# A change to a kernel

A Trainium2 kernel in raw Bass. Each change is traced through the code before it is run; then its result is given, and at the end why.

## The inputs

From the reference program:

~~~python
kernel_name = 'mk_rec_standalone_d1_rec_r8_1b6151'
~~~

The reference program's inputs, by name, type and shape:

~~~text
r_user_dense: float32 [1024, 25]
r_user_id: int32 [1024]
r_item_id: int32 [1024]
r_item_category: int32 [1024]
r_item_dur_bkt: int32 [1024]
r_item_dense: float32 [1024, 3]
r_history_seq: int32 [1024, 200]
L0_rec_user_W: float32 [25000, 64]
L0_rec_item_W: float32 [62500, 64]
L0_rec_cat_W: float32 [1000, 16]
L0_rec_dur_W: float32 [20, 8]
L0_rec_hist_W: float32 [62501, 64]
L0_rec_aW0: float32 [256, 64]
L0_rec_ab0: float32 [64]
L0_rec_aW1: float32 [64, 32]
L0_rec_ab1: float32 [32]
L0_rec_aW2: float32 [32, 1]
L0_rec_ab2: float32 [1]
L0_rec_mW0: float32 [244, 256]
L0_rec_mb0: float32 [256]
L0_rec_mW1: float32 [256, 128]
L0_rec_mb1: float32 [128]
L0_rec_mW2: float32 [128, 1]
L0_rec_mb2: float32 [1]
~~~

## The kernel

This version passes the check below. Parts that the changes do not touch are left out, as marked.

~~~python
from contextlib import ExitStack
import concourse.bass as bass
from concourse import mybir
ACT = mybir.ActivationFunctionType
ALU = mybir.AluOpType
AX = mybir.AxisListType
F32 = mybir.dt.float32
I32 = mybir.dt.int32
U32 = mybir.dt.uint32
def build_recommender(
    nc, user_dense, user_id, item_id, item_category, item_dur_bkt, item_dense, history_seq,
    user_W, item_W, cat_W, dur_W, hist_W, aW0, ab0, aW1, ab1, aW2, ab2,
    mW0, mb0, mW1, mb1, mW2, mb2, out,
):
    P = 128
    BATCH, HISTORY = history_seq.shape
    TILES = BATCH // P
    D = hist_W.shape[1]
    LAST = hist_W.shape[0] - 1
    LAST_KEY = float(-LAST)
    A0, A1 = aW0.shape[1], aW1.shape[1]
    UNIT = 8
    SLOTS = 2
    HALF = UNIT // 2
    N = HALF * P
    BLOCK = SLOTS * UNIT
    BLOCKS = -(-HISTORY // BLOCK)
    COLS = BLOCKS * BLOCK
    HEAD = 4
    LEAST = (HEAD - 1) * BLOCK
    REST_GROUP = 3
    REST_GROUPS = -(-(BLOCKS - HEAD) // REST_GROUP)
    REST_START = HEAD * BLOCK
    STARTS = BLOCK // HALF + 1
    DIGIT = 16
    C_DIM, DUR_DIM = cat_W.shape[1], dur_W.shape[1]
    UD, ID = user_dense.shape[1], item_dense.shape[1]
    X_UD = 2 * D
    X_ID = X_UD + UD
    X_POOL = X_ID + ID
    X_DIM = X_POOL + D
    X_IDS = X_DIM
    M0, M1 = mW0.shape[1], mW1.shape[1]
    X_HI = X_DIM - P
    CD_AT = -(-X_HI // 32) * 32
    CD = C_DIM + DUR_DIM
    X_K = CD_AT + CD
    LAG = 2
    CAT_CHUNKS = -(-cat_W.shape[0] // P)
    CHUNKS = CAT_CHUNKS + 1
    MASKED = -1000000000.0
    def per_row(ap):
        if len(ap.shape) == 1:
            return ap.rearrange("(p t) -> p t", t=TILES)
        return ap.rearrange("(p t) n -> p t n", t=TILES)
    ctx = ExitStack()
    with ctx:
        def sb(name, shape, dt=F32):
            return ctx.enter_context(nc.sbuf_tensor(name, shape, dt))
        def bank(name):
            return ctx.enter_context(nc.psum_tensor(name, [P, N], F32))
        def sem(name):
            return ctx.enter_context(nc.semaphore(name))
        def slot_sems(name):
            return [sem(f"{name}_{s}") for s in range(SLOTS)]
# ... lines 66 to 83 left out
        rank = sb("rank", [P, TILES])
        row_of = sb("row_of", [P, TILES + LAG + 2, TILES])
        ids_picked = sb("ids_picked", [P, 4, TILES])
        counts_picked = sb("counts_picked", [P, TILES])
# ... lines 88 to 122 left out
        SCORE_COLS = 2 * COLS + UNIT
# ... lines 124 to 137 left out
        pooled = sb("pooled", [P, D])
        x_slots = sb("x_slots", [P, TILES + LAG, 2 * D + 2])
        x = x_slots[:, LAG:, :]
        x_rows = sb("x_rows", [P, TILES, D + UD + ID])
        x_now = sb("x_now", [P, X_DIM + 2])
# ... lines 143 to 152 left out
        neg_mbias2 = sb("neg_mbias2", [P, 1])
        z_slots = sb("z_slots", [P, TILES + LAG])
        z = z_slots[:, LAG:]
        scores_out = sb("scores_out", [P, TILES])
        itemT = one_hot[0:D, 0:TILES, :].rearrange("d t p -> d (t p)")
# ... lines 158 to 164 left out
        p_misc, p_misc2 = bank("p_misc"), bank("p_misc2")
# ... lines 166 to 169 left out
        user_ids_loaded = sem("user_ids_loaded")
        ids_loaded = sem("ids_loaded")
        history_loaded = sem("history_loaded")
        attention_weights_loaded = sem("attention_weights_loaded")
# ... lines 174 to 183 left out
        needed_ready = sem("needed_ready")
        order_step = sem("order_step")
        pick_step = sem("pick_step")
        features_picked = sem("features_picked")
# ... lines 188 to 237 left out
        history_pooled = sem("history_pooled")
        x_taken = sem("x_taken")
        diagonals_ready = sem("diagonals_ready")
        x_transposed = sem("x_transposed")
        xT_copied = sem("xT_copied")
        one_hot_ready = sem("one_hot_ready")
        cd_summed = sem("cd_summed")
        cd_copied = sem("cd_copied")
        last_x_transposed = sem("last_x_transposed")
# ... lines 247 to 258 left out
        def blocks_of(columns):
            return (columns + (BLOCK - 1)) >> 4
        block_registers = {}
        def block_at(eng, group, n):
            eng.reg_mov(block_registers[eng], eng.snap(group * REST_GROUP + n + HEAD))
            return eng.snap(block_registers[eng], min_val=HEAD, max_val=BLOCKS - 1)
        def item_of(t):
            return x_slots[:, bass.ds(t + LAG, 1), 0:D]
        def columns_of(eng, t):
            return eng.value_load(needed[0:1, bass.ds(t, 1)], min_val=0, max_val=HISTORY)
        def load_passing(eng, name):
            tiles_passing = [eng.alloc_register(f"{name}_tiles_passing_{n}") for n in range(STARTS)]
            packed_tiles = eng.value_load(packed[0:1, 0:1], min_val=0, max_val=DIGIT ** STARTS - 1)
            for n in range(STARTS):
                eng.reg_mov(tiles_passing[n], eng.snap((packed_tiles >> (4 * n)) & (DIGIT - 1)))
            return tiles_passing
        MLP_LOADS = 16 * (12 + M0 // P)
        ATTENTION_LOADS = 16 * 14
        @block.sync
        def _(sp):
            sp.dma_start(ids[:, 1, :], per_row(user_id)).then_inc(user_ids_loaded, 16)
            sp.dma_start(history[:, :, :], per_row(history_seq)).then_inc(history_loaded, 16)
            sp.wait_ge(mlp_cleared, 1)
            full = cat_W.shape[0] // P
            for dst, src in (
                (cd_rows[:, 0:full, 0:C_DIM], cat_W[0:full * P, :].rearrange("(c p) n -> p c n", p=P)),
                (cd_rows[0:cat_W.shape[0] - full * P, full, 0:C_DIM], cat_W[full * P:, :]),
                (cd_rows[0:dur_W.shape[0], CAT_CHUNKS, C_DIM:CD], dur_W),
                (mw0_lo[:, :], mW0[0:P, :]), (mw0_hi[0:X_HI, :], mW0[P + CD:, :]), (mw0_hi[CD_AT:X_K, :], mW0[P:P + CD, :]),
                (mw1[:, :, :], mW1.rearrange("(c p) n -> p c n", p=P)), (mw2[:, :], mW2),
# ... lines 289 to 305 left out
            def gathered(b, s, columns):
                sp.reg_add(landed_count[b][s], landed_count[b][s], 16 * columns)
            def pass_on(b, s):
                sp.wait_ge(landed[b][s], landed_count[b][s])
                sp.sem_inc(rows_ready[s], 1)
            def pass_on_block(b):
                for s in range(SLOTS):
                    gathered(b, s, UNIT)
                    pass_on(b, s)
            def fill(g, s, start):
                sp.wait_ge(hist_kept[s], g)
                sp.wait_ge(transposed_hi[s], g)
                sp.sem_inc(sp_passed, 1)
                sp.dma_start(feat[:, (HEAD - 1) & 1, s, start:UNIT, 0:D],
                             last_row[:, :].unsqueeze(1).broadcast_to([P, UNIT - start, D])).then_inc(filled[s], 16)
                sp.reg_add(filled_count[s], filled_count[s], 16)
                sp.wait_ge(filled[s], filled_count[s])
                sp.sem_inc(sp_passed, 1)
# ... lines 324 to 357 left out
        def _(pool):
# ... lines 359 to 378 left out
            for t in range(TILES):
                pool.indirect_dma_start(
                    x[:, t, 0:D], None, item_W,
                    bass.IndirectOffsetOnAxis(ap=ids_clamped[:, 0, t:t + 1], axis=0),
                ).then_inc(items_landed, 16)
            def buffers_free(s, count):
                pool.wait_ge(hist_kept[s], count)
                pool.wait_ge(transposed_hi[s], count)
                pool.sem_inc(pool_passed, 1)
            def gather(b, s, columns, index):
                for k in columns:
                    pool.indirect_dma_start(
                        feat[:, b, s, k, 0:D], None, hist_W,
                        bass.IndirectOffsetOnAxis(ap=index[:, s * UNIT + k:s * UNIT + k + 1], axis=0),
                    ).then_inc(landed[b][s], 16)
# ... lines 394 to 402 left out
            with pool.Fori(0, TILES) as t:
# ... lines 404 to 407 left out
                for v in range(HEAD - 1):
                    pool.wait_ge(index_ready[v], t + 1)
                    for s in range(SLOTS):
                        buffers_free(s, before + late if v == 0 else before + v)
                        gather(v & 1, s, range(UNIT), index_head[:, v, :])
                pool.reg_mov(after_odd, 1)
# ... lines 414 to 444 left out
        def _(act):
            for n, table_ids in ((0, item_id), (2, item_category), (3, item_dur_bkt)):
                act.dma_start(ids[:, n, :], per_row(table_ids)).then_inc(ids_loaded, 16)
            for counted in (*hist_kept, *copied_lo, *copied_hi, *relu0_done, *relu1_done, *scored,
                            x_taken, xT_copied, m0_ready, m1_ready, z_ready):
                act.sem_inc(counted, 1)
            for counted in hist_kept:
# ... lines 452 to 483 left out
            nc.scalar.activation(h1[:, 1, :], p_h1[0:2 * A1, :], ACT.Relu, bias=b1[:, :]).then_inc(last_relu1, 1)
            act.wait_ge(users_landed, 16 * TILES)
            act.wait_ge(items_landed, 16 * TILES)
            act.wait_ge(needed_ready, 1)
            block_registers[act] = act.alloc_register("act_block")
            base = act.alloc_register("act_blocks")
            act.reg_mov(base, 1)
            late_at = act.alloc_register("act_late_scores")
            act.reg_mov(late_at, 2 * COLS)
            def relu1(s, g):
                act.wait_ge(layer2_done[s], g)
                act.wait_ge(layer1_done[s], g + 1)
                nc.scalar.activation(h1[:, s, :], p_h1[0:2 * A1, :], ACT.Relu, bias=b1[:, :]).then_inc(relu1_done[s], 1)
            def put_scores(s, g, at):
                act.wait_ge(layer2_done[s], g + 1)
                nc.scalar.activation(scores[:, bass.ds(at, UNIT)], p_score[:, s * UNIT:(s + 1) * UNIT], ACT.Identity,
                                     bias=b2[:, :]).then_inc(scored[s], 1)
            def exponentials(t):
                act.wait_ge(max_ready, t + 1)
                nc.scalar.activation(expd[:, :], tile_scores[:, :], ACT.Exp,
                                     bias=neg_max[:, :], accum_out=exp_sum[:, :]).then_inc(exp_ready, 1)
            def act_unit(t, v, g, s, b, between=lambda: None):
                act.wait_ge(rows_ready[s], g)
                nc.scalar.activation(
                    hist[:, bass.ds(t & 1, 1), bass.ds(v * BLOCK + s * UNIT, UNIT), :].rearrange("p a c d -> p (a c) d"),
                    feat[:, b, s, :, 0:D], ACT.Copy).then_inc(hist_kept[s], 1)
                act.wait_ge(transposed_lo[s], g + 1)
                nc.scalar.activation(featT[:, s, 0:N], p_lo[:, :], ACT.Copy).then_inc(copied_lo[s], 1)
                act.wait_ge(transposed_hi[s], g + 2)
                nc.scalar.activation(featT[:, s, N:2 * N], p_hi[:, :], ACT.Copy).then_inc(copied_hi[s], 1)
                relu1(1 - s, g)
                between()
                act.wait_ge(item_added[s], g + 1)
                nc.scalar.activation(h0[:, s, :], h0[:, s, :], ACT.Relu).then_inc(relu0_done[s], 1)
                if s == 0:
                    put_scores(1, g, act.snap(late_at, min_val=0, max_val=SCORE_COLS - UNIT))
                else:
                    put_scores(0, g, (t & 1) * COLS + v * BLOCK)
                    act.reg_mov(late_at, act.snap((t & 1) * COLS + v * BLOCK + UNIT))
            def take_x(t):
                if isinstance(t, int) and t == TILES:
                    act.wait_ge(history_pooled, t + 1)
                act.wait_ge(x_transposed, t + 1)
                nc.scalar.activation(x_now[:, D:2 * D].unsqueeze(1), x_slots[:, bass.ds(t, 1), 0:D], ACT.Copy)
                if isinstance(t, int) and t > TILES:
                    nc.scalar.activation(x_now[:, X_DIM:], x_slots[:, t, 2 * D:], ACT.Copy).then_inc(x_taken, 1)
                else:
                    nc.scalar.activation(x_now[:, X_POOL:].unsqueeze(1), x_slots[:, bass.ds(t, 1), D:], ACT.Copy).then_inc(x_taken, 1)
                act.wait_ge(x_taken, t + 2)
                act.sem_inc(act_passed, 1)
                for n in range(2):
                    ins = nc.scalar.activation(ids_diagonal[:, n, :], identity[:, :], ACT.Copy,
                                               scale=x_now[:, X_IDS + n:X_IDS + n + 1])
                ins.then_inc(diagonals_ready, 1)
            def copy_xT(t):
                act.wait_ge(m0_summed, t + 1)
                act.wait_ge(x_transposed, t + 2)
                last = nc.scalar.activation(xT_lo[:, :], p_xT[0], ACT.Copy)
                if not (isinstance(t, int) and t > TILES):
                    last = nc.scalar.activation(xT_hi[0:X_HI, :], p_xT[1][0:X_HI, :], ACT.Copy)
                last.then_inc(xT_copied, 1)
            def copy_cd(t):
                act.wait_ge(cd_summed, t + 2)
                nc.scalar.activation(xT_hi[CD_AT:X_K, :], p_cd, ACT.Copy).then_inc(cd_copied, 1)
            def copy_last_xT():
                act.wait_ge(last_x_transposed, 1)
                nc.scalar.activation(xT_hi[0:X_HI, :], p_xT[1][0:X_HI, :], ACT.Copy).then_inc(last_xT_copied, 1)
            def relu_m0(t):
                act.wait_ge(m1_summed, t + 1)
                act.wait_ge(m0_summed, t + 2)
                for m in range(M0 // P):
                    ins = nc.scalar.activation(m0[:, m, :], p_m0[:, m * P:(m + 1) * P], ACT.Relu, bias=mbias0[:, m:m + 1])
                ins.then_inc(m0_ready, 1)
            def relu_m1(t):
                act.wait_ge(m2_summed, t + 1)
                act.wait_ge(m1_summed, t + 2)
                nc.scalar.activation(m1[:, :], p_m1, ACT.Relu, bias=mbias1[:, :]).then_inc(m1_ready, 1)
            def put_z(t):
                act.wait_ge(m2_summed, t + 2)
                nc.scalar.activation(z_slots[:, bass.ds(t, 1)], p_z, ACT.Copy).then_inc(z_ready, 1)
            mlp_steps = {(0, 0): take_x, (0, 1): copy_xT, (1, 0): copy_cd, (1, 1): relu_m0, (2, 0): relu_m1, (2, 1): put_z}
            with act.Fori(0, TILES) as t:
                columns = columns_of(act, t + 1)
                before = act.snap(base, min_val=1, max_val=TILES * BLOCKS + 1)
                act.wait_ge(history_pooled, t + 1)
                act.sem_inc(act_passed, 1)
                act.wait_ge(scores_reset, t + 1)
                act.sem_inc(act_passed, 1)
                for v in range(HEAD - 1):
                    for s in range(SLOTS):
                        act_unit(t, v, before + v, s, v & 1, (lambda: exponentials(t)) if (v, s) == (0, 1) else (lambda: None))
                        if (v, s) in mlp_steps:
                            mlp_steps[v, s](t)
                with act.If(columns > LEAST):
                    for s in range(SLOTS):
                        act_unit(t, HEAD - 1, before + (HEAD - 1), s, (HEAD - 1) & 1)
                    with act.If(columns > REST_START):
                        with act.Fori(0, REST_GROUPS) as group:
                            with act.If(columns > group * (REST_GROUP * BLOCK) + REST_START):
                                with act.Fori(0, REST_GROUP) as n:
                                    with act.If(columns > (group * REST_GROUP + n) * BLOCK + REST_START):
                                        v = block_at(act, group, n)
                                        for s in range(SLOTS):
                                            act_unit(t, v, before + v, s, 0)
                act.reg_add(base, base, act.snap(blocks_of(columns)))
            g = act.snap(base, min_val=1, max_val=TILES * BLOCKS + 1)
            relu1(1, g)
            put_scores(1, g, act.snap(late_at, min_val=0, max_val=SCORE_COLS - UNIT))
            exponentials(TILES)
            for position in sorted(mlp_steps):
                mlp_steps[position](TILES)
                if mlp_steps[position] == copy_xT:
                    take_x(TILES + 1)
            copy_xT(TILES + 1)
            copy_cd(TILES + 1)
# ... lines 599 to 602 left out
            act.wait_ge(sigmoid_step, 1)
            act.wait_ge(z_ready, TILES + LAG + 1)
            nc.scalar.activation(z, z, ACT.Exp, scale=-1.0, bias=neg_mbias2[:, :]).then_inc(exp_z, 1)
        @block.tensor
        def _(pe):
            for counted in (*transposed_lo, *transposed_hi, *layer0_done, *layer1_done, *layer2_done,
                            x_transposed, cd_summed, m0_summed, m1_summed, m2_summed):
                pe.sem_inc(counted, 1)
            for counted in transposed_hi:
                pe.sem_inc(counted, 1)
            pe.wait_ge(identity_step, 2)
            pe.wait_ge(order_step, 8)
            nc.tensor.transpose(p_misc[0:TILES, 0:P], counts_picked[:, :], identity[:, :]).then_inc(counts_transposed, 1)
            pe.wait_ge(counts_step, 2)
# ... lines 617 to 643 left out
                last = nc.tensor.matmul(p_score[:, k:UNIT:HALF], h1[:, 1, k * P:(k + 1) * P], w2[:, :],
                                        start=True, stop=True)
            last.then_inc(last_l2, 1)
            pe.wait_ge(last_scored, 1)
            pe.wait_ge(mlp_loaded, MLP_LOADS)
            pe.wait_ge(needed_ready, 1)
            block_registers[pe] = pe.alloc_register("pe_block")
            base = pe.alloc_register("pe_blocks")
            pe.reg_mov(base, 1)
            def layer1(s, g):
                pe.wait_ge(relu1_done[1 - s], g if s == 1 else g + 1)
                pe.wait_ge(relu0_done[s], g if s == 1 else g + 1)
                nc.tensor.matmul(p_h1[0:2 * A1, :], w1[:, :], h0[:, s, :], start=True, stop=True).then_inc(layer1_done[s], 1)
            def layer2(s, g):
                pe.wait_ge(scored[s], g)
                pe.wait_ge(relu1_done[s], g + 1)
                for k in range(HALF):
                    last = nc.tensor.matmul(p_score[:, s * UNIT + k:(s + 1) * UNIT:HALF],
                                            h1[:, s, k * P:(k + 1) * P], w2[:, :], start=True, stop=True)
                last.then_inc(layer2_done[s], 1)
            def pe_unit(g, s, b):
                pe.wait_ge(product_ready[s], g + 1)
                pe.wait_ge(copied_lo[1 - s], g + s)
                for k in range(HALF):
                    last = nc.tensor.transpose(p_lo[:, k * P:(k + 1) * P], feat[:, b, s, k, :], identity[:, :])
                last.then_inc(transposed_lo[s], 1)
                pe.wait_ge(copied_hi[1 - s], g + s)
                for k in range(HALF):
                    last = nc.tensor.transpose(p_hi[:, k * P:(k + 1) * P], feat[:, b, s, HALF + k, :], identity[:, :])
                last.then_inc(transposed_hi[s], 1)
                layer1(1 - s, g)
                pe.wait_ge(item_added[s], g)
                pe.wait_ge(copied_lo[s], g + 1)
                nc.tensor.matmul(p_h0[s][0:A0, :], w0[:, :], featT[:, s, 0:N], start=True, stop=True)
                pe.wait_ge(copied_hi[s], g + 1)
                nc.tensor.matmul(p_h0[s][A0:2 * A0, :], w0[:, :], featT[:, s, N:2 * N],
                                 start=True, stop=True).then_inc(layer0_done[s], 1)
                layer2(1 - s, g)
            def transpose_x(t):
                pe.wait_ge(one_hot_ready, t + 1)
                pe.wait_ge(xT_copied, t + 1)
                pe.wait_ge(features_picked, t + 1)
                pe.wait_ge(diagonals_ready, t + 1)
                nc.tensor.transpose(p_xT[0], x_now[:, 0:P], identity[:, :])
                if not (isinstance(t, int) and t > TILES):
                    nc.tensor.transpose(p_xT[1][0:X_HI, :], x_now[:, P:X_DIM], identity[:, :])
                for n in range(2):
                    last = nc.tensor.matmul(p_ids[:, n * P:(n + 1) * P], ones[:, :], ids_diagonal[:, n, :],
                                            start=True, stop=True)
                last.then_inc(x_transposed, 1)
            def sum_cd(t):
                pe.wait_ge(z_ready, t + 1)
                pe.wait_ge(one_hot_ready, t + 2)
                for c in range(CHUNKS):
                    last = nc.tensor.matmul(p_cd, cd_rows[:, c, :], one_hot[:, c, :], start=(c == 0), stop=(c == CHUNKS - 1))
                last.then_inc(cd_summed, 1)
            def transpose_last_x():
                pe.wait_ge(history_pooled, TILES + LAG)
                nc.tensor.transpose(p_xT[1][0:X_HI, :], x_now[:, P:X_DIM], identity[:, :]).then_inc(last_x_transposed, 1)
                pe.wait_ge(last_xT_copied, 1)
            def sum_m0(t):
                pe.wait_ge(m0_ready, t + 1)
                pe.wait_ge(xT_copied, t + 2)
                pe.wait_ge(cd_copied, t + 1)
                for m in range(M0 // P):
                    nc.tensor.matmul(p_m0[:, m * P:(m + 1) * P], mw0_lo[:, m * P:(m + 1) * P], xT_lo[:, :],
                                     start=True, stop=False)
                    last = nc.tensor.matmul(p_m0[:, m * P:(m + 1) * P], mw0_hi[:, m * P:(m + 1) * P], xT_hi[:, :],
                                            start=False, stop=True)
                last.then_inc(m0_summed, 1)
            def sum_m1(t):
                pe.wait_ge(m1_ready, t + 1)
                pe.wait_ge(m0_ready, t + 2)
                for m in range(M0 // P):
                    last = nc.tensor.matmul(p_m1, mw1[:, m, :], m0[:, m, :], start=(m == 0), stop=(m == M0 // P - 1))
                last.then_inc(m1_summed, 1)
            def sum_m2(t):
                pe.wait_ge(m1_ready, t + 2)
                nc.tensor.matmul(p_z, m1[:, :], mw2[:, :], start=True, stop=True).then_inc(m2_summed, 1)
            mlp_steps = {(0, 1): transpose_x, (1, 0): sum_cd, (1, 1): sum_m0, (2, 0): sum_m1, (2, 1): sum_m2}
            with pe.Fori(0, TILES) as t:
                columns = columns_of(pe, t + 1)
                before = pe.snap(base, min_val=1, max_val=TILES * BLOCKS + 1)
                for v in range(HEAD - 1):
                    for s in range(SLOTS):
                        pe_unit(before + v, s, v & 1)
                        if (v, s) in mlp_steps:
                            mlp_steps[v, s](t)
                with pe.If(columns > LEAST):
                    for s in range(SLOTS):
                        pe_unit(before + (HEAD - 1), s, (HEAD - 1) & 1)
                    with pe.If(columns > REST_START):
                        with pe.Fori(0, REST_GROUPS) as group:
                            with pe.If(columns > group * (REST_GROUP * BLOCK) + REST_START):
                                with pe.Fori(0, REST_GROUP) as n:
                                    with pe.If(columns > (group * REST_GROUP + n) * BLOCK + REST_START):
                                        for s in range(SLOTS):
                                            pe_unit(before + block_at(pe, group, n), s, 0)
                pe.reg_add(base, base, pe.snap(blocks_of(columns)))
            g = pe.snap(base, min_val=1, max_val=TILES * BLOCKS + 1)
            layer1(1, g)
            layer2(1, g)
            for position in sorted(mlp_steps):
                mlp_steps[position](TILES)
            transpose_x(TILES + 1)
            sum_cd(TILES + 1)
            transpose_last_x()
            sum_m0(TILES + 1)
            sum_m1(TILES + 1)
            sum_m2(TILES + 1)
        @block.vector
        def _(dve):
            for counted in (*product_ready, *item_added, block_sorted, history_pooled):
                dve.sem_inc(counted, 1)
            dve.sem_inc(sort_step, 4)
            dve.sem_inc(one_hot_ready, 1)
            dve.sem_inc(pool_step, 3)
            for never_written, value in ((ones, 1.0), (masked, MASKED), (own_exp, 0.0), (pooled, 0.0), (scores, 0.0),
                                         (xT_hi, 0.0)):
                nc.vector.memset(never_written[:, :], value).then_inc(cleared, 1)
            nc.vector.memset(x_slots[:, 0:LAG, :], 0.0).then_inc(cleared, 1)
            for n in range(STARTS):
                last = nc.vector.memset(digits[:, n:n + 1], float(DIGIT ** n))
            last.then_inc(cleared, 1)
            nc.vector.memset(row_of[:, :, :], 0.0).then_inc(cleared, 1)
            def clamp_ids(tables, step):
                for n, table in tables:
                    last = nc.vector.tensor_scalar(ids_f[:, n, :], ids[:, n, :], 0.0, float(table.shape[0]), ALU.is_lt, ALU.mult)
                last.then_inc(clamp_step, 1)
                dve.wait_ge(clamp_step, step + 1)
                for n, table in tables:
                    last = nc.vector.tensor_tensor(ids_f[:, n, :], ids_f[:, n, :], ids[:, n, :], ALU.add)
                last.then_inc(clamp_step, 1)
                dve.wait_ge(clamp_step, step + 2)
                for n, table in tables:
                    last = nc.vector.tensor_scalar(ids_clamped[:, 1, :] if n == 1 else ids_f[:, n, :], ids_f[:, n, :], 0.0,
                                                   float(table.shape[0] - 1), ALU.max, ALU.min)
                return last
            dve.wait_ge(user_ids_loaded, 16)
            clamp_ids([(1, user_W)], 0).then_inc(ids_step, 1)
            dve.wait_ge(ids_loaded, 16 * 3)
            clamp_ids([(0, item_W), (2, cat_W), (3, dur_W)], 2).then_inc(order_step, 1)
            nc.vector.memset(needed[:, 0:TILES + 1], 0)
            nc.vector.memset(needed[:, TILES + 1:TILES + 3], LEAST).then_inc(keys_step, 2)
            dve.wait_ge(numbers_step, 4)
            nc.vector.tensor_copy(row_numbers[:, :], row_numbers_i[:, :])
            nc.vector.tensor_copy(half_starts[:, :], half_starts_i[:, :])
            nc.vector.tensor_copy(numbers[:, :, :], numbers_i[:, :, :]).then_inc(order_step, 1)
            dve.wait_ge(history_loaded, 16)
            nc.vector.tensor_scalar(wrapped[:, :, :], history[:, :, :], 0.0, float(LAST + 1), ALU.is_lt,
                                    ALU.mult).then_inc(keys_step, 1)
            dve.wait_ge(keys_step, 3)
            nc.vector.tensor_tensor(wrapped[:, :, :], wrapped[:, :, :], history[:, :, :], ALU.add).then_inc(keys_step, 1)
            dve.wait_ge(keys_step, 4)
            nc.vector.tensor_scalar(wrapped[:, :, :], wrapped[:, :, :], 0.0, float(LAST), ALU.max,
                                    ALU.min).then_inc(keys_step, 1)
            dve.wait_ge(keys_step, 5)
            nc.vector.scalar_tensor_tensor(out=keys[:, 0:TILES, :], in0=history[:, :, :], scalar=0.0,
                                           in1=wrapped[:, :, :], op0=ALU.is_equal, op1=ALU.subtract).then_inc(keys_step, 1)
            dve.wait_ge(keys_step, 6)
            for t in range(TILES):
                last = nc.vector.tensor_scalar(wrapped[:, t, :], keys[:, t, :], LAST_KEY, 0.0, ALU.is_gt, ALU.add,
                                               accum_out=counts[:, t:t + 1])
            last.then_inc(counts_step, 1)
            dve.wait_ge(order_step, 2)
            dve.wait_ge(counts_step, 1)
            nc.vector.scalar_tensor_tensor(out=rank_by[:, :], in0=counts[:, :], scalar=float(TILES), in1=numbers[:, 0, :],
                                           op0=ALU.mult, op1=ALU.add).then_inc(order_step, 1)
            dve.wait_ge(order_step, 3)
            by_row = [P, TILES, TILES]
            nc.vector.tensor_tensor(beats[:, :, :], rank_by[:, :].unsqueeze(1).broadcast_to(by_row),
                                    rank_by[:, :].unsqueeze(2).broadcast_to(by_row), ALU.is_gt).then_inc(order_step, 1)
            dve.wait_ge(order_step, 4)
            nc.vector.tensor_reduce(rank[:, :], beats[:, :, :], op=ALU.add, axis=AX.X).then_inc(order_step, 1)
            dve.wait_ge(order_step, 5)
            dve.wait_ge(cleared, 9)
            nc.vector.tensor_tensor(row_of[:, LAG:LAG + TILES, :], rank[:, :].unsqueeze(1).broadcast_to(by_row),
                                    numbers[:, 1, :].unsqueeze(2).broadcast_to(by_row), ALU.is_equal).then_inc(order_step, 1)
            dve.wait_ge(order_step, 6)
            tile_rows = row_of[:, LAG:LAG + TILES, :]
            id_products = picked_flat[:, 0:4 * TILES * TILES].rearrange("p (n t r) -> p n t r", n=4, t=TILES)
            count_products = picked_flat[:, 4 * TILES * TILES:5 * TILES * TILES].rearrange("p (t r) -> p t r", t=TILES)
            nc.vector.tensor_tensor(id_products, ids_f[:, :, :].unsqueeze(2).broadcast_to([P, 4, TILES, TILES]),
                                    tile_rows.unsqueeze(1).broadcast_to([P, 4, TILES, TILES]), ALU.mult)
            nc.vector.tensor_tensor(count_products, counts[:, :].unsqueeze(1).broadcast_to(by_row), tile_rows,
                                    ALU.mult).then_inc(order_step, 1)
            dve.wait_ge(order_step, 7)
            nc.vector.tensor_reduce(ids_picked[:, :, :], id_products, op=ALU.add, axis=AX.X)
            nc.vector.tensor_reduce(counts_picked[:, :], count_products, op=ALU.add, axis=AX.X).then_inc(order_step, 1)
            dve.wait_ge(order_step, 8)
            nc.vector.tensor_copy(ids_clamped[:, 0, :], ids_picked[:, 0, :]).then_inc(ids_step, 1)
            for n in range(2):
                nc.vector.tensor_copy(x[:, :, 2 * D + n], ids_picked[:, 2 + n, :])
            def pick_keys(t):
                return nc.vector.tensor_tensor(picked, keys[:, :, :],
                                               row_of[:, bass.ds(t + LAG, 1), :].rearrange("p a r -> p (a r)").unsqueeze(2)
                                               .broadcast_to([P, TILES, HISTORY]), ALU.mult)
            def sum_keys(destination):
                return nc.vector.tensor_reduce(destination, picked.rearrange("p r c -> p c r"), op=ALU.add, axis=AX.X)
            def load_keys():
                return nc.vector.tensor_copy(unsorted[:, :], keys_next[:, :])
            def pick_features(t, picks):
                dve.wait_ge(x_transposed, t + 1)
                dve.wait_ge(pick_step, picks)
                dve.sem_inc(dve_passed, 1)
                products = picked_flat[:, 0:TILES * (D + UD + ID)].rearrange("p (r c) -> p r c", r=TILES)
                nc.vector.tensor_tensor(products, x_rows[:, :, :],
                                        row_of[:, bass.ds(t, 1), :].rearrange("p a r -> p (a r)").unsqueeze(2)
                                        .broadcast_to([P, TILES, D + UD + ID]), ALU.mult).then_inc(pick_step, 1)
                dve.wait_ge(pick_step, picks + 1)
                for destination, source in ((x_now[:, 0:D], products[:, :, 0:D]), (x_now[:, X_UD:X_POOL], products[:, :, D:])):
                    last = nc.vector.tensor_reduce(destination, source.rearrange("p r c -> p c r"), op=ALU.add, axis=AX.X)
                last.then_inc(features_picked, 1)
                dve.wait_ge(features_picked, t + 1)
                dve.sem_inc(pick_step, 1)
            found = top[:, :, :].rearrange("p s c -> p (s c)")
            def sort_block(t, v, sorted_before):
                dve.wait_ge(block_sorted, sorted_before)
                for s in range(SLOTS):
                    dve.wait_ge(sort_step, sorted_before * 4 + 2 * s)
                    dve.sem_inc(dve_passed, 1)
                    nc.vector.max(out=top[:, s, :], in_=unsorted[:, :]).then_inc(sort_step, 1)
                    dve.wait_ge(sort_step, sorted_before * 4 + 2 * s + 1)
                    dve.sem_inc(dve_passed, 1)
                    nc.vector.match_replace(out=unsorted[:, :], in_to_replace=top[:, s, :], in_values=unsorted[:, :],
                                            imm_value=LAST_KEY).then_inc(sort_step, 1)
                nc.vector.tensor_copy(keys_sorted[:, bass.ds(t + 1, 1), bass.ds(v * BLOCK, BLOCK)], found.unsqueeze(1))
            def index_block(destination):
                nc.vector.tensor_scalar(destination, found, -1.0, 0.0, ALU.mult, ALU.max).then_inc(block_sorted, 1)
            def index_head_block(v, sorted_before):
                index_block(index_head[:, v, :])
                dve.wait_ge(block_sorted, sorted_before + 1)
                dve.sem_inc(index_ready[v], 1)
            def index_rest_block(t, v):
                index_block(index_rest_sorted[:, bass.ds(t & 1, 1), bass.ds((v - HEAD) * BLOCK, BLOCK)]
                            .rearrange("p a c -> p (a c)"))
# ... lines 880 to 942 left out
            sum_keys(keys_next[:, :]).then_inc(pick_step, 1)
            columns0 = columns_of(dve, 1)
            with dve.If(columns0 > LEAST):
                sort_block(0, HEAD - 1, HEAD)
                index_head_block(HEAD - 1, HEAD)
                with dve.If(columns0 > REST_START):
                    with dve.Fori(HEAD, BLOCKS) as v:
                        with dve.If(columns0 > v * BLOCK):
                            sort_block(0, v, v + 1)
                            index_rest_block(0, v)
            dve.wait_ge(last_l2, 1)
            nc.vector.tensor_scalar(last_score[:, :], p_score[:, 0:TILES], b2[:, :], None, ALU.add).then_inc(last_scored, 1)
            dve.wait_ge(last_scored, 1)
            block_registers[dve] = dve.alloc_register("dve_block")
            base = dve.alloc_register("dve_blocks")
            dve.reg_mov(base, 1)
            pooled_base = dve.alloc_register("dve_blocks_pooled")
            dve.reg_mov(pooled_base, 1)
            rest_count = dve.alloc_register("dve_rest_count")
            dve.reg_mov(rest_count, 0)
            TILE_STEPS = 8
            TILE_PICKS = 4
            def softmax(t, steps_before):
                tile_keys = keys_sorted[:, bass.ds(t, 1), 0:HISTORY]
                nc.vector.tensor_copy(tile_scores[:, :], scores[:, bass.ds(((t + 1) & 1) * COLS, HISTORY)]).then_inc(tile_step, 1)
                nc.vector.tensor_scalar(padding[:, :].unsqueeze(1), tile_keys, 0.5, None, ALU.is_gt).then_inc(tile_step, 1)
                dve.wait_ge(tile_step, steps_before + 3)
                dve.sem_inc(dve_passed, 1)
                nc.vector.copy_predicated(tile_scores[:, :], padding[:, :], masked[:, :]).then_inc(tile_step, 1)
                dve.wait_ge(tile_step, steps_before + 4)
                nc.vector.tensor_reduce(neg_max[:, :], tile_scores[:, :], op=ALU.max, axis=AX.X, negate=True).then_inc(max_ready, 1)
                dve.wait_ge(exp_ready, t + 1)
                nc.vector.reciprocal(inv_sum[:, :], exp_sum[:, :]).then_inc(tile_step, 1)
                nc.vector.scalar_tensor_tensor(out=last_exp[:, :].unsqueeze(1), in0=tile_keys, scalar=LAST_KEY,
                                               in1=expd[:, :].unsqueeze(1), op0=ALU.is_le, op1=ALU.mult,
                                               accum_out=last_exp_sum[:, :]).then_inc(tile_step, 1)
                dve.wait_ge(tile_step, steps_before + 6)
                nc.vector.tensor_tensor(own_exp[:, 0:HISTORY], expd[:, :], last_exp[:, :], ALU.subtract).then_inc(tile_step, 1)
                nc.vector.tensor_scalar(pooled[:, :], last_row[:, :], last_exp_sum[:, :], None, ALU.mult).then_inc(tile_step, 1)
                dve.wait_ge(tile_step, steps_before + 8)
                dve.sem_inc(dve_passed, 1)
            def finish_pooling(t):
                nc.vector.tensor_scalar(x_slots[:, bass.ds(t, 1), D:2 * D], pooled[:, :].unsqueeze(1),
                                        inv_sum[:, :], None, ALU.mult).then_inc(history_pooled, 1)
            def dve_unit(t, g, s, b, between):
                dve.wait_ge(rows_ready[s], g)
                nc.vector.tensor_tensor(feat[:, b, s, :, D:2 * D], feat[:, b, s, :, 0:D],
                                        item_of(t).broadcast_to([P, UNIT, D]), ALU.mult).then_inc(product_ready[s], 1)
                between()
                dve.wait_ge(layer1_done[s], g + s)
                dve.wait_ge(layer0_done[s], g + 1)
                nc.vector.tensor_tensor(
                    h0[:, s, :].rearrange("p (k b) -> p k b", k=HALF), p_h0[s][:, :].rearrange("p (k b) -> p k b", k=HALF),
                    item_term[:, bass.ds(t * P, P)].unsqueeze(1).broadcast_to([P, HALF, P]),
                    ALU.add).then_inc(item_added[s], 1)
            def mark_ids(t):
                dve.wait_ge(cd_summed, t + 1)
                dve.wait_ge(xT_copied, t + 2)
                nc.vector.tensor_tensor(one_hot[:, 0:CAT_CHUNKS, :], p_ids[:, 0:P].unsqueeze(1).broadcast_to([P, CAT_CHUNKS, P]),
                                        row_numbers[:, :].unsqueeze(2).broadcast_to([P, CAT_CHUNKS, P]), ALU.is_equal)
                nc.vector.tensor_tensor(one_hot[:, CAT_CHUNKS, :], p_ids[:, P:2 * P], row_numbers[:, 0:1].broadcast_to([P, P]),
                                        ALU.is_equal).then_inc(one_hot_ready, 1)
            columns_at = [dve.alloc_register(f"dve_columns_{name}") for name in ("before", "now", "next", "most")]
            dve.reg_mov(columns_at[0], 0)
            dve.reg_mov(columns_at[1], columns_of(dve, 1))
            dve.reg_mov(columns_at[2], columns_of(dve, 2))
            dve.reg_mov(columns_at[3], dve.value_load(needed_most[0:1, 0:1], min_val=0, max_val=HISTORY))
            with dve.Fori(0, TILES) as t:
                columns_before, columns, columns_next, columns_most = (
                    dve.snap(register, min_val=0, max_val=HISTORY) for register in columns_at)
                before = dve.snap(base, min_val=1, max_val=(TILES - 1) * BLOCKS + 1)
                sorted_before = dve.snap(before + blocks_of(columns))
                pooled_before = dve.snap(pooled_base, min_val=1, max_val=TILES * BLOCKS + 1)
                steps_before = dve.snap(t * TILE_STEPS)
                picks = dve.snap(t * TILE_PICKS + 2)
                dve.wait_ge(sort_step, sorted_before * 4)
                dve.wait_ge(pick_step, picks)
                load_keys().then_inc(tile_step, 1)
                nc.vector.tensor_copy(scores[:, bass.ds((t & 1) * COLS, COLS)],
                                      last_score[:, bass.ds(t, 1)].broadcast_to([P, COLS])).then_inc(scores_reset, 1)
                dve.wait_ge(tile_step, steps_before + 1)
                dve.sem_inc(dve_passed, 1)
                for v in range(HEAD - 1):
                    def sort_next():
                        sort_block(t + 1, v, sorted_before + v)
                        if v == 0:
                            pick_features(t, picks)
                        if v == 1:
                            mark_ids(t)
                        if v == 2:
                            dve.wait_ge(pick_step, picks + 2)
                            pick_keys(t + 2).then_inc(pick_step, 1)
                    def pool_last():
                        index_head_block(v, sorted_before + v)
                        if v == 0:
                            dve.wait_ge(scored[1], before + 1)
                            softmax(t, steps_before)
                        with dve.If(columns_before > v * BLOCK):
                            pool_block(t + 1, v, pooled_before + v)
                        if v == 2:
                            dve.wait_ge(pick_step, picks + 3)
                            sum_keys(keys_next[:, :]).then_inc(pick_step, 1)
                    dve_unit(t, before + v, 0, v & 1, sort_next)
                    dve_unit(t, before + v, 1, v & 1, pool_last)
                    if v == 1:
                        columns_later = columns_of(dve, t + 3)
                        columns_most_later = dve.value_load(needed_most[0:1, bass.ds(t + 1, 1)], min_val=0, max_val=HISTORY)
                with dve.If(columns_most > LEAST):
                    v = HEAD - 1
                    with dve.If(columns > LEAST):
                        def sort_next():
                            with dve.If(columns_next > LEAST):
                                sort_block(t + 1, v, sorted_before + v)
                        def pool_last():
                            with dve.If(columns_next > LEAST):
                                index_head_block(v, sorted_before + v)
                            with dve.If(columns_before > LEAST):
                                pool_block(t + 1, v, pooled_before + v)
# ... lines 1061 to 1078 left out
                                        def sort_next():
                                            with dve.If(columns_next > start):
                                                sort_block(t + 1, v, sorted_before + v)
                                                index_rest_block(t + 1, v)
                                        def pool_last():
                                            with dve.If(columns_before > start):
                                                pool_block(t + 1, v, pooled_before + v)
# ... lines 1086 to 1135 left out
_INS = ['r_user_dense', 'r_user_id', 'r_item_id', 'r_item_category', 'r_item_dur_bkt', 'r_item_dense', 'r_history_seq',
# ... lines 1137 to 1139 left out
def kernel(**inputs):
# ... lines 1141 to 1146 left out
    for name in _INS:
        a = np.ascontiguousarray(inputs[name])
        arrays[f"in_{name}"] = a
        args.append(nc.dram_tensor(f"in_{name}", a.shape, _mybir.dt.from_np(a.dtype), kind="ExternalInput").ap())
    batch = inputs['r_history_seq'].shape[0]
    out = nc.dram_tensor("out_0", [batch], _mybir.dt.float32, kind="ExternalOutput").ap()
# ... lines 1153 to 1156 left out
~~~

## The check

Each version is built for the chip and then run in the instruction-level simulator with its race detector on. The run must end, and the outputs must be finite and agree with the reference within bounds. A version can fail by a data race, a semaphore race, a deadlock, NaN or inf, wrong values, a read of memory that it has not written, or a refusal by the build. The simulator fills memory that was never written with NaN and refuses most reads of bytes that still belong to an earlier tile. The race detector takes semaphore waits and drains, with what follows from them, as order. Queue order serves between TensorE's matmuls and transposes, except in the row-tile case below; on another engine it does not order a compute instruction's write after an earlier compute instruction's read, whatever the distance. It also counts as data races, when nothing orders them, two engines on one PSUM bank and 32-partition quadrant, reads included; two matmuls from different row tiles of one tiling mode into one bank and quadrant; and two Pool instructions in which different Q7 cores both read or both write the same 16 partitions, the cores being counted from each operand's start partition. A wait on an engine's compute instruction covers its earlier compute instructions. Most reads of SBUF or PSUM bytes last written under another tensor's name are refused, padding included.

## Change 1, to the kernel above

~~~diff
--- before.py
+++ after.py
@@ -538,6 +538,8 @@
             def copy_xT(t):
                 act.wait_ge(m0_summed, t + 1)
                 act.wait_ge(x_transposed, t + 2)
+                if isinstance(t, int) and t > TILES:
+                    act.wait_ge(one_hot_ready, t + 2)
                 last = nc.scalar.activation(xT_lo[:, :], p_xT[0], ACT.Copy)
                 if not (isinstance(t, int) and t > TILES):
                     last = nc.scalar.activation(xT_hi[0:X_HI, :], p_xT[1][0:X_HI, :], ACT.Copy)
@@ -745,7 +747,8 @@
             layer2(1, g)
             for position in sorted(mlp_steps):
                 mlp_steps[position](TILES)
-            transpose_x(TILES + 1)
+                if mlp_steps[position] == sum_m0:
+                    transpose_x(TILES + 1)
             sum_cd(TILES + 1)
             transpose_last_x()
             sum_m0(TILES + 1)
@@ -781,8 +784,6 @@
                 return last
             dve.wait_ge(user_ids_loaded, 16)
             clamp_ids([(1, user_W)], 0).then_inc(ids_step, 1)
-            dve.wait_ge(ids_loaded, 16 * 3)
-            clamp_ids([(0, item_W), (2, cat_W), (3, dur_W)], 2).then_inc(order_step, 1)
             nc.vector.memset(needed[:, 0:TILES + 1], 0)
             nc.vector.memset(needed[:, TILES + 1:TILES + 3], LEAST).then_inc(keys_step, 2)
             dve.wait_ge(numbers_step, 4)
@@ -805,6 +806,8 @@
                 last = nc.vector.tensor_scalar(wrapped[:, t, :], keys[:, t, :], LAST_KEY, 0.0, ALU.is_gt, ALU.add,
                                                accum_out=counts[:, t:t + 1])
             last.then_inc(counts_step, 1)
+            dve.wait_ge(ids_loaded, 16 * 3)
+            clamp_ids([(0, item_W), (2, cat_W), (3, dur_W)], 2).then_inc(order_step, 1)
             dve.wait_ge(order_step, 2)
             dve.wait_ge(counts_step, 1)
             nc.vector.scalar_tensor_tensor(out=rank_by[:, :], in0=counts[:, :], scalar=float(TILES), in1=numbers[:, 0, :],
@@ -997,7 +1000,10 @@
                     ALU.add).then_inc(item_added[s], 1)
             def mark_ids(t):
                 dve.wait_ge(cd_summed, t + 1)
-                dve.wait_ge(xT_copied, t + 2)
+                if isinstance(t, int) and t > TILES:
+                    dve.wait_ge(x_transposed, t + 2)
+                else:
+                    dve.wait_ge(xT_copied, t + 2)
                 nc.vector.tensor_tensor(one_hot[:, 0:CAT_CHUNKS, :], p_ids[:, 0:P].unsqueeze(1).broadcast_to([P, CAT_CHUNKS, P]),
                                         row_numbers[:, :].unsqueeze(2).broadcast_to([P, CAT_CHUNKS, P]), ALU.is_equal)
                 nc.vector.tensor_tensor(one_hot[:, CAT_CHUNKS, :], p_ids[:, P:2 * P], row_numbers[:, 0:1].broadcast_to([P, P]),
~~~

### Trace

1. Hunks in order.
- a: `copy_xT` on ScalarE gains `act.wait_ge(one_hot_ready, t + 2)` for t = TILES+1 only, before the read of `p_xT[0]`.
- b: `transpose_x(TILES + 1)` on TensorE moves from after `sum_m2(TILES)` to right after `sum_m0(TILES)`; touches `p_xT[0]`, `p_ids`, `x_transposed`.
- c, d: the wait on `ids_loaded` and the second `clamp_ids` (`ids_f`, `clamp_step`, `order_step`) move below the `counts` loop.
- e: `mark_ids(TILES + 1)` waits `x_transposed >= t + 2` instead of `xT_copied >= t + 2`.

2. Counts, with T = TILES. The counters below are primed with 1. After step t, `x_transposed`, `xT_copied`, `one_hot_ready`, `cd_summed`, `m0_summed`, `m1_summed`, `m2_summed`, `m0_ready`, `m1_ready` and `z_ready` stand at t+2. `diagonals_ready` and `features_picked` are not in the printed priming lists and stand at t+1. Trips 0..T-1 have a register t, so the `isinstance` branches are false and the loop body is unchanged; t = T fails `t > TILES`.

3. New tail orders.
- PE: transpose_x(T), sum_cd(T), sum_m0(T), transpose_x(T+1), sum_m1(T), sum_m2(T), sum_cd(T+1), transpose_last_x, sum_m0(T+1) onward.
- ACT: take_x(T), copy_xT(T), take_x(T+1), copy_cd(T), relu_m0(T), relu_m1(T), put_z(T), copy_xT(T+1), copy_cd(T+1).
- The DVE tail calls (`mark_ids(T)`, `mark_ids(T+1)`, `pick_features(T+1)`, `pool_block`) are left out.

4. Can the earlier transpose_x(T+1) block for ever? It needs `one_hot_ready` T+2 (mark_ids(T), already required by sum_cd(T)), `xT_copied` T+2 (copy_xT(T), required by sum_m0(T)), `diagonals_ready` T+2 (take_x(T+1), ahead of relu_m0(T) on ACT, needing only `x_transposed` T+2) and `features_picked` T+2. `pick_features(T+1)` as printed waits on `x_transposed` T+2 and `pick_step`, none from sum_m1(T) or sum_m2(T). No cycle.

5. Does hunks a and e together form a cycle? The old wait had mark_ids(T+1) behind copy_xT(T+1); the new has the reverse. mark_ids(T+1) needs `cd_summed` T+2 (sum_cd(T)) and `x_transposed` T+3 (transpose_x(T+1)), and raises `one_hot_ready` to T+3. copy_xT(T+1) waits for that value, plus `m0_summed` T+2 and `x_transposed` T+3. sum_cd(T+1) needs `z_ready` T+2 from put_z(T), which precedes copy_xT(T+1) on ACT. Every wait is reachable.

6. Data read by mark_ids(T+1): `p_ids` is written by the matmul carrying `then_inc(x_transposed, 1)`, so T+3 covers it. Its write of `one_hot` follows sum_cd(T)'s read through `cd_summed` T+2. The PE overwrite of `p_ids` follows mark_ids(T) through `one_hot_ready` T+2; the overwrite of `p_xT[0]` follows copy_xT(T) through `xT_copied` T+2.

7. Bank conflicts. The Trainium skill, page "PSUM — Partial Sum Buffer", states that two engines on one bank and quadrant collide even on different columns and even for two reads. The bank placement of `p_xT`, `p_ids`, `p_cd`, `p_m0`, `p_m1`, `p_z` is left out. The pairs hunk b and e newly allow:
- PE transpose_x(T+1) (writes `p_xT[0]`, `p_ids`) against copy_cd(T) (reads `p_cd`): sum_m0(T) waits `cd_copied` T+1 just before; the priming of `cd_copied` is not printed, but sum_m0 reads the rows copy_cd writes, and unprimed T+1 is exactly copy_cd(T). Ordered.
- The same writes against relu_m0(T) reading `p_m0`: relu_m0(T) waits only `m1_summed` T+1 and `m0_summed` T+2. No wait orders them; a race exists if `p_m0` shares a bank with `p_xT[0]` or `p_ids`.
- DVE mark_ids(T+1) reading `p_ids` against relu_m0(T), sum_m1(T), relu_m1(T), sum_m2(T), put_z(T): formerly all ahead of `x_transposed` T+3 or `xT_copied` T+3; now unordered.
- mark_ids(T+1) against copy_xT(T+1): closed by hunk a.

8. What the printed waits say about sharing. `mark_ids` waiting on `xT_copied` pairs `p_ids` with `p_xT`. `sum_cd` waiting on `z_ready` pairs `p_cd` with `p_z`. With only `p_misc` and `p_misc2` printed at 512 columns each, `p_xT` (2×128) plus `p_ids` (256) fills exactly 512, leaving no column there for `p_m1`, `p_z` or `p_cd`. `p_m0` is not shown inside that bank by any printed line. The open pairs of step 7 therefore are not shown to collide.

9. Hunks c, d. `order_step` still receives two increments (the `numbers` copy, then the clamp) before `dve.wait_ge(order_step, 2)`; only their order swaps, both on DVE, and the printed waits are 2 and above. `clamp_step` waits 3 and 4 still follow increments 3 and 4, with nothing else on it between. `ids_f[:, 0/2/3]` is first read by `id_products` after `order_step` 6. `ids_clamped[:, 0]` is still written after `order_step` 8. The `needed` memsets, `keys` chain and `counts` use none of the clamped ids, and keep their own `keys_step`, `numbers_step`, `history_loaded` waits.

10. Weighing. No deadlock, count mismatch or unwritten read appears. The riskiest new access is mark_ids(T+1) reading `p_ids` earlier; `dve.wait_ge(x_transposed, t + 2)` orders it after the writer and `act.wait_ge(one_hot_ready, t + 2)` keeps ACT off that bank. The residual risk is a bank shared with `p_m0`, `p_m1` or `p_z`, which the printed lines do not show. The forecast is a pass.

Verdict before the run: it passes the check (chance of passing: 73 in 100).

### Result

The version failed with a data race.

~~~text
PsumBankConflict: PSUM bank conflict (core 0): PE WRITE(p_misc) and the earlier Activation READ(p_misc) both use PSUM bank 6, partitions 0-31, and nothing orders them: the earlier instruction is Activation instruction #511 and engine PE is only synchronized with Activation instructions through #510.
Prior Instruction I-1241 : ACT Activation wait:S[one_hot_ready]>=11 out=[dt.float32@xT_lo_set:[[128, 128], [1, 128]]] in=[dt.float32@p_misc_set:[[512, 128], [1, 128]], 0, 1, 0] func=ActivationFunctionType.Copy  update:S[xT_copied]++1
Current Instruction I-1763 :  PE Matmult wait:S[history_pooled]>=10 out=[dt.float32@p_misc_set+128:[[512, 92], [1, 128]]] in=[dt.float32@identity_set:[[128, 128], [1, 128]], dt.float32@x_now_set+128:[[222, 128], [1, 92]]] start_tensor_calc=True stop_tensor_calc=True is_transpose=True tile_size=(128, 128) tile_position=(0, 0)  update:S[last_x_transposed]++1
~~~

## Trying a fix

The message puts PE's write of `p_misc` from column 128 (waiting `history_pooled` >= 10: `transpose_last_x`, TILES = 8) against Activation #511's read of column 0 on (waiting `one_hot_ready` >= 11: `copy_xT(TILES + 1)`). PE is synchronized only through #510, likely `put_z(TILES)`, by `z_ready` >= 10 in `sum_cd(TILES + 1)`. Before, the chain was `copy_xT(TILES + 1)`, `xT_copied` 11, `mark_ids(TILES + 1)`, `one_hot_ready` 11, `sum_cd(TILES + 1)`, `transpose_last_x`. Hunk e's `dve.wait_ge(x_transposed, t + 2)` cut it; now `one_hot_ready` 11 releases both sides. Step 7 paired only the earlier transpose and `mark_ids`. PE must wait for `xT_copied` 11 before its transpose. Doing so in `transpose_last_x` keeps `mark_ids` early; `sum_m0(TILES + 1)` waits too late.

~~~diff
--- before.py
+++ after.py
@@ -702,4 +702,5 @@
             def transpose_last_x():
                 pe.wait_ge(history_pooled, TILES + LAG)
+                pe.wait_ge(xT_copied, TILES + 3)
                 nc.tensor.transpose(p_xT[1][0:X_HI, :], x_now[:, P:X_DIM], identity[:, :]).then_inc(last_x_transposed, 1)
                 pe.wait_ge(last_xT_copied, 1)
~~~

With one priming step and copies for 0 to TILES+1, `xT_copied` ends at TILES+3, so the wait covers exactly the copy named. That copy needs `m0_summed` 10, `x_transposed` 11 and `one_hot_ready` 11, none of which comes from `transpose_last_x`, so no cycle arises. The remaining risk is another order that ran through the old wait, in the DVE tail or the closing lines left out. A pass is likely. Chance of passing: 88 in 100.

The patched version passed the check.

The passing run confirms that the added wait removes the reported conflict; the patched version was not run on a chip. It cures the fault, keeps every hunk, and gives up only an overlap that one bank forbids. "PE must wait for `xT_copied` 11" is too strong: the old wait in `mark_ids` also supplied the order, but putting it back takes back hunk e and, with hunk a kept, deadlocks, because `copy_xT(TILES + 1)` waits for the `one_hot_ready` 11 that `mark_ids(TILES + 1)` raises. The calls in the DVE tail are left out, so the link through `mark_ids(TILES + 1)` is read from its printed body and the counts. No hunk was tested alone.

## Why change 1 failed

The deciding rule is the check's, and the Trainium skill, page "PSUM — Partial Sum Buffer", states it too: two engines may not use one bank and quadrant at once, even on disjoint columns. Before the change, the wait in `mark_ids` carried the copy's completion to TensorE. By that page, an overlap on a chip raises `PSUM_COLLISION` and mostly gives the reader wrong data; whether the two accesses overlap in time on a chip was not tested.

The trace in hindsight. Step 7 listed "The pairs hunk b and e newly allow" and omitted `copy_xT(T+1)` against `transpose_last_x`, though step 3 wrote down both. Step 5 saw that "The old wait had mark_ids(T+1) behind copy_xT(T+1); the new has the reverse", yet tested the reversal only for a cycle. It did not ask what the removed `dve.wait_ge(xT_copied, t + 2)` had ordered further on. Following `one_hot_ready` into `sum_cd` and the next TensorE instruction would have shown a write to `p_xT[1]` with no printed wait on `xT_copied` for that copy. Step 8 had already inferred both `p_xT` halves in one bank, which the message confirms.

Step 10's "keeps ACT off that bank" holds against VectorE's read, not against TensorE's later write. Its placing of the residual risk in a bank shared with `p_m0`, `p_m1` or `p_z` was false: the race lay between the two halves of `p_xT`, in printed lines. The open pairs of step 7 remain unchanged in the patched version, and the check did not report them there.

To carry over. When a change removes or reverses a semaphore wait, follow the waiting instruction's own increment to the engines that wait on it, and recheck their later accesses until another wait restores the order: the removed wait may have been the only link ordering them against another engine's access to the same SBUF bytes, or to the same PSUM bank and quadrant, disjoint columns included.
